# A change to a kernel

A Trainium2 kernel in Tile. Each change is traced through the code before it is run; then its result is given, and at the end why.

## The inputs

From the reference program:

~~~python
kernel_name = 'mk_xattn_seq_d2_seqx_r2_eb1a96'
~~~

The reference program's inputs, by name, type and shape:

~~~text
x: float32 [4, 1024, 1024]
ctx_2048: float32 [4, 64, 1024]
mask_Bx1xSxS2_ff0: float32 [4, 1, 1024, 64]
mask_BxS2_bf1: bool [4, 64]
L0_xattn_Wq: float32 [1024, 1024]
L0_xattn_bq: float32 [1024]
L0_xattn_Wk: float32 [1024, 256]
L0_xattn_bk: float32 [256]
L0_xattn_Wv: float32 [1024, 256]
L0_xattn_bv: float32 [256]
L0_xattn_Wo: float32 [1024, 1024]
L0_xattn_bo: float32 [1024]
L0_xattn_gamma: float32 [1024]
L0_xattn_beta: float32 [1024]
L1_xattn_Wq: float32 [1024, 1024]
L1_xattn_Wk: float32 [1024, 1024]
L1_xattn_Wv: float32 [1024, 1024]
L1_xattn_Wo: float32 [1024, 1024]
L1_xattn_ln_gamma: float32 [1024]
L1_xattn_ln_beta: float32 [1024]
L1_xattn_gate: float32 [1]
~~~

## The kernel

This version passes the check below.

~~~python
from contextlib import ExitStack
import concourse.bass as bass
import concourse.tile as tile
from concourse import mybir
from concourse.masks import make_identity
from concourse._compat import with_exitstack
F32 = mybir.dt.float32
U8 = mybir.dt.uint8
AF = mybir.ActivationFunctionType
ALU = mybir.AluOpType
AX = mybir.AxisListType
P = 128
H = 1024
KC = H // P
HK = KC // 2
HW = H // 2
B = 4
L = 1024
S = 64
NTOK = B * L
SUB = 8
TB = SUB * P
HT = TB // 2
NSUB = NTOK // P
NBLK = NTOK // TB
NPAIR = NSUB // 2
Q = 32
NQ = P // Q
QW = H // NQ
PPB = NPAIR // B
SCALE0 = 1.0 / 32.0**0.5
SCALE1 = 64.0**-0.5
EPS0 = 1e-6
EPS1 = 1e-5
MASKED = -3.0e38
LEAST_MAX = -1.0e38
@with_exitstack
def tile_two_cross_attentions(
    ctx: ExitStack,
    tc: tile.TileContext,
    x: bass.AP,
    cx: bass.AP,
    mask0: bass.AP,
    mask1: bass.AP,
    wq0: bass.AP,
    bq0: bass.AP,
    wk0: bass.AP,
    bk0: bass.AP,
    wv0: bass.AP,
    bv0: bass.AP,
    wo0: bass.AP,
    bo0: bass.AP,
    gamma0: bass.AP,
    beta0: bass.AP,
    wq1: bass.AP,
    wk1: bass.AP,
    wv1: bass.AP,
    wo1: bass.AP,
    gamma1: bass.AP,
    beta1: bass.AP,
    gate: bass.AP,
    y: bass.AP,
):
    nc = tc.nc
    def sub_ap(t):
        return slice(t * P, (t + 1) * P)
    const = ctx.enter_context(tc.tile_pool(name="const", bufs=1))
    dram = ctx.enter_context(tc.tile_pool(name="dram", bufs=1, space=bass.MemoryType.DRAM))
    wpool = ctx.enter_context(tc.tile_pool(name="weights", bufs=7))
    small = ctx.enter_context(tc.tile_pool(name="small", bufs=4))
    ps_wx = ctx.enter_context(tc.tile_pool(name="ps_wx", bufs=4, space=bass.MemoryType.PSUM))
    ps_one = ctx.enter_context(tc.tile_pool(name="ps_one", bufs=2, space=bass.MemoryType.PSUM))
    ps_big = ctx.enter_context(tc.tile_pool(name="ps_big", bufs=1, space=bass.MemoryType.PSUM))
    def big():
        return ps_big.tile([P, 1024], F32, tag="big", name="big")
    def one():
        return ps_one.tile([P, 512], F32, tag="one", name="one")
    def wx():
        return ps_wx.tile([P, 512], F32, tag="wx", name="wx")
    x1 = [dram.tile([2 * P, H], F32, tag=f"x1_{t}", name=f"x1_{t}") for t in range(NPAIR)]
    p1 = [dram.tile([2 * P, H], F32, tag=f"p1_{t}", name=f"p1_{t}") for t in range(NPAIR)]
    xTd = {t: dram.tile([P, KC, TB], F32, tag=f"xT_{t}", name=f"xTd_{t}") for t in range(2, NBLK)}
    oTd = [dram.tile([P, KC, 2 * P], F32, tag=f"oT_{t}", name=f"oTd_{t}") for t in range(NPAIR)]
    qTd = [dram.tile([P, KC, TB], F32, tag=f"qT_{t}", name=f"qTd_{t}") for t in range(NBLK)]
    v0d = dram.tile([B * S, 256], F32, tag="v0d", name="v0d")
    kTd = dram.tile([P, KC, B * S], F32, tag="kTd", name="kTd")
    vTd = dram.tile([P, KC, B * S], F32, tag="vTd", name="vTd")
    ad = dram.tile([B, H, H], F32, tag="ad", name="ad")
    bd = dram.tile([B, H, H], F32, tag="bd", name="bd")
    def open_pool(stack, name, bufs, side="left"):
        return stack.enter_context(tc.tile_pool(name=name, bufs=bufs, side=side, reuse_waits="tile"))
    def new_block(tag, name):
        return wpool.tile([P, HK, HW], F32, tag=tag, name=name)
    def block_of(w, i, j, tag, name, turned=False):
        t = new_block(tag, name)
        cols = slice(j * HW, (j + 1) * HW)
        if turned:
            rows = w.rearrange("(a k j) o -> a j k o", a=NQ, j=Q)
            for a in range(NQ):
                nc.sync.dma_start(
                    out=t[a * Q : (a + 1) * Q], in_=rows[a, :, i * HK : (i + 1) * HK, cols]
                )
        else:
            nc.sync.dma_start(
                out=t, in_=w[i * HW : (i + 1) * HW, cols].rearrange("(k p) o -> p k o", p=P)
            )
        return t
    def left_weight(w, tag, name):
        r = {"A11": block_of(w, 0, 0, tag, f"{name}_A11", True)}
        r["S2"] = new_block(tag, f"{name}_S2")
        r["S3"] = block_of(w, 0, 1, tag, f"{name}_A21", True)
        r["S1"] = new_block(tag, f"{name}_S1")
        r["S4"] = new_block(tag, f"{name}_S4")
        r["A22"] = block_of(w, 1, 1, tag, f"{name}_A22", True)
        r["A12"] = block_of(w, 1, 0, tag, f"{name}_A12", True)
        tt = nc.vector.tensor_tensor
        return r, [
            lambda: tt(r["S1"], r["S3"], r["A22"], ALU.add),
            lambda: tt(r["S3"], r["A11"], r["S3"], ALU.subtract),
            lambda: tt(r["S2"], r["S1"], r["A11"], ALU.subtract),
            lambda: tt(r["S4"], r["A12"], r["S2"], ALU.subtract),
        ]
    def right_sums(r):
        tt = nc.vector.tensor_tensor
        return [
            lambda: tt(r["T1"], r["T1"], r["B11"], ALU.subtract),
            lambda: tt(r["T2"], r["B22"], r["T1"], ALU.subtract),
            lambda: tt(r["T3"], r["T2"], r["B11"], ALU.subtract),
            lambda: tt(r["N4"], r["B21"], r["T2"], ALU.subtract),
        ]
    def right_weight(w, tag, name, turned=False):
        r = {"B11": block_of(w, 0, 0, tag, f"{name}_B11", turned)}
        r["T1"] = block_of(w, 0, 1, tag, f"{name}_B12", turned)
        r["B22"] = block_of(w, 1, 1, tag, f"{name}_B22", turned)
        r["B21"] = block_of(w, 1, 0, tag, f"{name}_B21", turned)
        for n in ("T3", "T2", "N4"):
            r[n] = new_block(tag, f"{name}_{n}")
        return r, right_sums(r)
    def run(steps):
        for s in steps:
            s()
    attention = ExitStack()
    kv0pool = open_pool(attention, "kv0", 1, "right")
    rows_cm = ExitStack()
    xpool = open_pool(rows_cm, "xrows", 4, "right")
    stpool = open_pool(rows_cm, "xturned", 2, "right")
    scratch_cm = ExitStack()
    scratch = open_pool(scratch_cm, "scratch", 1)
    cnat = []
    for i in range(2):
        t = scratch.tile([P, H], F32, tag="cnat", name=f"ctx_{i}", bufs=2)
        nc.sync.dma_start(out=t, in_=cx[i * P : (i + 1) * P, :])
        cnat.append(t)
    wkv0 = []
    for w, n in ((wk0, "wk0"), (wv0, "wv0")):
        t = wpool.tile([P, KC, 256], F32, tag="wb", name=n)
        nc.sync.dma_start(out=t, in_=w.rearrange("(k p) o -> p k o", p=P))
        wkv0.append(t)
    def constant(ap, shape, name, dt=F32, pool=const):
        t = pool.tile(shape, dt, tag=name, name=name)
        nc.sync.dma_start(out=t, in_=ap)
        return t
    bk_sb = constant(bk0, [P, 2], "bk")
    bv_sb = constant(bv0.partition_broadcast(P), [P, 256], "bv", F32, scratch)
    bq_sb = constant(bq0, [P, KC], "bq")
    gamma1_sb = constant(gamma1, [P, KC], "gamma1")
    beta1_sb = constant(beta1, [P, KC], "beta1")
    mask1_sb = constant(mask1.partition_broadcast(P), [P, B, S], "mask1", U8)
    gate_sb = constant(gate.partition_broadcast(P), [P, 1], "gate")
    w1k = {(i, j): block_of(wk1, i, j, "wb", f"wk1_{i}{j}") for j in range(2) for i in range(2)}
    w1v = {(i, j): block_of(wv1, i, j, "wb", f"wv1_{i}{j}") for j in range(2) for i in range(2)}
    w_q, w_q_sums = left_weight(wq0, "wa", "wq0")
    def load_quarters(t, rows, queue=nc.sync):
        v = rows.rearrange("(u i) (a w) -> a i u w", i=Q, a=NQ)
        for a in range(NQ):
            queue.dma_start(out=t[a * Q : (a + 1) * Q], in_=v[a])
    def pair_rows(blk, i):
        if blk is None:
            return None
        xq = xpool.tile([P, 2 * NQ, QW], F32, tag="x", name=f"xq{blk}_{i}")
        at = blk * TB + i * 2 * P
        load_quarters(xq, x[at : at + 2 * P, :])
        return xq
    later = [(blk, i) for blk in xTd for i in range(4)]
    order = [(0, i) for i in range(4)] + later + [(1, i) for i in range(4)] + [(None, 0)] * 3
    ahead = [pair_rows(*order.pop(0)) for _ in range(3)]
    def next_rows():
        ahead.append(pair_rows(*order.pop(0)))
        return ahead.pop(0)
    ident = const.tile([P, P], F32, tag="ident", name="ident")
    make_identity(nc, ident)
    key_bias = const.tile([P, B, S], F32, tag="kbias", name="key_bias")
    nc.vector.tensor_copy(key_bias, mask1_sb)
    nc.vector.tensor_scalar(key_bias, key_bias, 1.0, -MASKED, ALU.subtract, ALU.mult)
    def normalize_steps(t, eps, name, late=False):
        st = small.tile([P, 2, 6], F32, tag="st", name=f"st_{name}")
        mv = small.tile([P, 2], F32, tag="mv", name=f"mv_{name}")
        rstd = small.tile([P, 1], F32, tag="rstd", name=f"rstd_{name}")
        def stats(i):
            r = nc.vector.bn_stats(st[:, i, :], t[:, i * 512 : (i + 1) * 512])
            if late:
                tc.keep_in_program_order(r)
        def deviation():
            nc.vector.bn_aggr(mv, st.rearrange("p a b -> p (a b)"))
            nc.vector.tensor_scalar(rstd, mv[:, 1:2], eps, None, ALU.add)
            nc.scalar.activation(rstd, rstd, AF.Sqrt)
        def scale():
            nc.vector.reciprocal(rstd, rstd)
            nc.vector.tensor_scalar(t, t, mv[:, 0:1], rstd, ALU.subtract, ALU.mult)
        return [lambda: stats(0), lambda: stats(1), deviation, scale]
    def transpose_ctx(layer):
        ct = scratch.tile([P, KC, B * S], F32, tag="ct", name=f"ctxT{layer}", bufs=2)
        for k in range(KC):
            ps = one() if k % 2 else wx()
            for i in range(2):
                nc.tensor.transpose(ps[:, i * P : (i + 1) * P], cnat[i][:, sub_ap(k)], ident)
            if layer == 0 and k % 2:
                nc.scalar.copy(ct[:, k, :], ps[:, 0:256])
            elif layer == 0:
                nc.vector.tensor_copy(ct[:, k, :], ps[:, 0:256])
            else:
                nc.vector.tensor_scalar(
                    ct[:, k, :], ps[:, 0:256], gamma1_sb[:, k : k + 1], beta1_sb[:, k : k + 1],
                    ALU.mult, ALU.add,
                )
        return ct
    kv0 = kv0pool.tile([P, 2048], F32, tag="kv0", name="kv0")
    nc.gpsimd.memset(kv0, 0.0)
    k0bd = kv0[:, 0:1024].rearrange("p (b c n) -> p b c n", b=B, c=2)
    v0bd = kv0[:, 1024:2048].rearrange("p (b c i n) -> p b c i n", b=B, c=2, i=2)
    ct = transpose_ctx(0)
    for c in range(2):
        ps = one()
        for k in range(KC):
            nc.tensor.matmul(
                ps[:, 0:256], wkv0[0][:, k, sub_ap(c)], ct[:, k, :], start=(k == 0), stop=(k == KC - 1)
            )
        for j in range(4):
            q = slice(j * 32, (j + 1) * 32)
            nc.vector.tensor_scalar(
                k0bd[q, :, c, (j % 2) * S : (j % 2 + 1) * S], ps[q, 0:256].rearrange("p (b s) -> p b s", b=B),
                bk_sb[q, c : c + 1], None, ALU.add,
            )
    for i in range(2):
        run(normalize_steps(cnat[i], EPS1, f"ctx{i}", True))
    for bb in range(2):
        ps = one()
        for k in range(KC):
            nc.tensor.matmul(
                ps[:, 0:256], ct[:, k, sub_ap(bb)], wkv0[1][:, k, :],
                start=(k == 0), stop=(k == KC - 1),
            )
        v = scratch.tile([P, 256], F32, tag="v0", name=f"v0_{bb}", bufs=2)
        nc.vector.tensor_tensor(v, ps[:, 0:256], bv_sb, ALU.add)
        nc.sync.dma_start(out=v0d[sub_ap(bb), :], in_=v)
    for e in range(2):
        for i in range(2):
            j = 2 * i + e
            for c in range(2):
                at = c * P + j * 32
                nc.sync.dma_start(
                    out=v0bd[e * S : (e + 1) * S, :, c, i, e * 32 : (e + 1) * 32],
                    in_=v0d[:, at : at + 32].rearrange("(b s) d -> s b d", b=B),
                )
    ct = transpose_ctx(1)
    kv1 = []
    for w, dst, n in ((w1k, kTd, "k1"), (w1v, vTd, "v1")):
        kvT = stpool.tile([P, KC, B * S], F32, tag="st", name=n)
        for c in range(KC):
            ps = one() if c % 2 else wx()
            for k in range(KC):
                nc.tensor.matmul(
                    ps[:, 0:256], w[k // HK, c // HK][:, k % HK, sub_ap(c % HK)], ct[:, k, :],
                    start=(k == 0), stop=(k == KC - 1),
                )
            nc.scalar.copy(kvT[:, c, :], ps[:, 0:256])
        kv1.append((dst, kvT))
    tanh_gate = const.tile([P, 1], F32, tag="tanh", name="tanh_gate")
    nc.scalar.activation(tanh_gate, gate_sb, AF.Tanh)
    run(w_q_sums)
    def two():
        b = big()
        return [b[:, 0:512], b[:, 512:1024]]
    def turn(nat, dst, banks=None):
        for h in range(2):
            ps = banks[h] if banks else one()
            for k in range(HK):
                nc.tensor.transpose(ps[:, sub_ap(k)], nat[:, sub_ap(h * HK + k)], ident)
            nc.scalar.copy(dst(h), ps.rearrange("p (k l) -> p k l", k=HK))
    def turn_quarters(t, dst, ks):
        k0, k1 = ks
        nc.vector.transpose(
            dst.rearrange("p k (u i) -> p k u i", i=Q),
            t[:, :, k0 * Q : k1 * Q].rearrange("p u (k j) -> p k u j", j=Q),
        )
    def left_out(o, pool, name):
        a11, a21 = o[:, 0:HK, 0:P], o[:, 0:HK, P : 2 * P]
        a12, a22 = o[:, HK:KC, 0:P], o[:, HK:KC, P : 2 * P]
        s = {n: pool.tile([P, HK, P], F32, tag=n, name=f"{n}_{name}") for n in ("S1", "S2", "S4")}
        nc.vector.tensor_tensor(s["S1"], a21, a22, ALU.add)
        nc.vector.tensor_tensor(s["S2"], s["S1"], a11, ALU.subtract)
        nc.vector.tensor_tensor(a21, a11, a21, ALU.subtract)
        nc.vector.tensor_tensor(s["S4"], a12, s["S2"], ALU.subtract)
        return {"A11": a11, "A12": a12, "A22": a22, "S3": a21, **s}
    def project(a, w, r, fill, bias=None):
        fresh = set()
        def product(bank, s, m, first, last):
            for k in range(HK):
                nc.tensor.matmul(
                    bank, a[s][:, k, :], w[m][:, k, :],
                    start=first and k == 0, stop=last and k == HK - 1, skip_group_check=True,
                )
        def add(u, n, bank):
            at = r[u][:, n * 512 : (n + 1) * 512]
            if bias is None or (u, n) in fresh:
                nc.vector.tensor_tensor(at, bank, at, ALU.add)
            else:
                fresh.add((u, n))
                at = at.rearrange("p (h s) -> p h s", s=S)
                nc.vector.tensor_tensor(
                    at, bank.rearrange("p (h s) -> p h s", s=S),
                    bias.unsqueeze(1).to_broadcast([P, 512 // S, S]), ALU.add,
                )
        share = -(-len(fill) // 7)
        def others():
            for _ in range(min(share, len(fill))):
                fill.pop(0)()
        X, V = wx(), wx()
        product(X, "A11", "B11", True, False)
        add(0, 0, X)
        others()
        product(X, "S2", "T2", False, False)
        add(1, 0, X)
        others()
        product(V, "S3", "T3", True, False)
        add(1, 1, V)
        others()
        product(X, "S1", "T1", False, False)
        add(1, 1, X)
        others()
        product(X, "S4", "B22", False, True)
        add(0, 1, X)
        others()
        product(V, "A22", "N4", False, True)
        add(1, 0, V)
        others()
        W = wx()
        product(W, "A12", "B21", True, True)
        add(0, 0, W)
        others()
    def softmax_front(s, floor, name):
        mx = small.tile([P, 16], F32, tag="mx", name=f"mx_{name}")
        def largest():
            nc.vector.tensor_reduce(mx, s, AX.X, ALU.max)
            if floor:
                nc.vector.tensor_scalar(mx, mx, LEAST_MAX, None, ALU.max)
        def powers():
            nc.vector.tensor_tensor(s, s, mx.unsqueeze(2).to_broadcast([P, 16, S]), ALU.subtract)
            nc.scalar.activation(s, s, AF.Exp)
        return [largest, powers]
    def softmax_back(s, name, by_chunk=None):
        sm = small.tile([P, 16], F32, tag="sm", name=f"sm_{name}")
        def total():
            nc.vector.tensor_reduce(sm, s, AX.X, ALU.add)
            nc.vector.reciprocal(sm, sm)
        def divide():
            if by_chunk is None:
                nc.vector.tensor_tensor(s, s, sm.unsqueeze(2).to_broadcast([P, 16, S]), ALU.mult)
                return
            for a in range(NQ):
                h = slice(a * 4, (a + 1) * 4)
                nc.vector.tensor_tensor(
                    by_chunk.rearrange("p (c e a j) -> p a c e j", e=2, a=NQ, j=Q)[:, a],
                    s[:, h].rearrange("p c (e j) -> p c e j", e=2),
                    sm[:, h].unsqueeze(2).unsqueeze(3).to_broadcast([P, 4, 2, Q]),
                    ALU.mult,
                )
        return [total, divide]
    scratch_cm.close()
    queries_cm = ExitStack()
    etmp = open_pool(queries_cm, "etmp", 2)
    def rows0(blk):
        r = {
            n: new_block("wb", f"x{n}_{blk}") for n in ("B11", "B21", "T1", "B22", "T3", "T2", "N4")
        }
        taken = []
        def load(n):
            h, u = {"B11": (0, 0), "T1": (0, 1), "B22": (1, 1), "B21": (1, 0)}[n]
            nc.sync.dma_start(
                out=r[n], in_=xTd[blk][:, h * HK : (h + 1) * HK, u * HT : (u + 1) * HT]
            )
        def fill(n):
            h, u = {"B11": (0, 0), "T1": (0, 1), "B22": (1, 1), "B21": (1, 0)}[n]
            for i in range(2):
                if len(taken) <= 2 * u + i:
                    taken.append(next_rows())
                turn_quarters(
                    taken[2 * u + i], r[n][:, :, i * 2 * P : (i + 1) * 2 * P],
                    (h * HK, (h + 1) * HK),
                )
        f = load if blk in xTd else fill
        sums = right_sums(r)
        def b22():
            f("B22")
            run(sums[:3])
        def b21():
            f("B21")
            sums[3]()
        return r, {21: lambda: f("B11"), 24: lambda: f("T1"), 25: b22, 27: b21}
    def store_turned(blk, i):
        xq = next_rows()
        st = stpool.tile([P, KC, 2 * P], F32, tag="st", name=f"st{blk}_{i}")
        for h in range(2):
            turn_quarters(xq, st[:, h * HK : (h + 1) * HK, :], (h * HK, (h + 1) * HK))
        nc.sync.dma_start(out=xTd[blk][:, :, i * 2 * P : (i + 1) * 2 * P], in_=st)
    def query_steps(blk, rows):
        tmp = {}
        def product(bank, a, b, i, first, last):
            for k in range(HK):
                nc.tensor.matmul(
                    bank, w_q[a][:, k, sub_ap(i)], rows[b][:, k, :],
                    start=first and k == 0, stop=last and k == HK - 1, skip_group_check=True,
                )
        def keep(name, bank, i, h):
            t = tmp[name] = etmp.tile([P, HT], F32, tag=name, name=f"{name}_{blk}_{i}")
            m = h * HK + i
            nc.scalar.activation(t, bank, AF.Identity, bias=bq_sb[:, m : m + 1])
        def put(name, i, h, u):
            nc.sync.dma_start(out=qTd[blk][:, h * HK + i, u * HT : (u + 1) * HT], in_=tmp[name])
        def add(name, bank, i, h, u):
            nc.vector.tensor_tensor(tmp[name], bank, tmp[name], ALU.add)
            put(name, i, h, u)
        def p1(i):
            X = tmp["X"] = wx()
            product(X, "A11", "B11", i, True, False)
            keep("e", X, i, 0)
        def p2(i):
            W = wx()
            product(W, "A12", "B21", i, True, True)
            add("e", W, i, 0, 0)
        def p6(i):
            product(tmp["X"], "S2", "T2", i, False, False)
            keep("z", tmp["X"], i, 1)
        def p7(i):
            V = tmp["V"] = wx()
            product(V, "S3", "T3", i, True, False)
        def p5(i):
            product(tmp["X"], "S1", "T1", i, False, False)
            keep("u", tmp["X"], i, 1)
            add("u", tmp["V"], i, 1, 1)
        def p4(i):
            product(tmp["V"], "A22", "N4", i, False, True)
            add("z", tmp["V"], i, 1, 0)
        def p3(i):
            product(tmp["X"], "S4", "B22", i, False, True)
            keep("f", tmp["X"], i, 0)
            put("f", i, 0, 1)
        return [lambda i=i, p=p: p(i) for i in range(HK) for p in (p1, p6, p7, p5, p3, p4, p2)]
    probs = {}
    def attend0(t):
        b = t * P // L
        q = qpool.tile([P, KC, P], F32, tag="q", name=f"q0_{t}")
        nc.sync.dma_start(out=q, in_=qTd[t // SUB][:, :, sub_ap(t % SUB)])
        m = small.tile([P, S], F32, tag="m0", name=f"m0_{t}")
        nc.sync.dma_start(out=m, in_=mask0[sub_ap(t), :])
        def front(c):
            ps = big()
            for g in range(4):
                for i in range(2):
                    on, at = slice(i * 64, (i + 1) * 64), i * 512 + g * P
                    nc.tensor.matmul(
                        ps[:, at : at + P], q[on, c * 4 + g, :], k0bd[on, b, c, :],
                        start=True, stop=True,
                    )
            s = probs[t, c] = spool.tile([P, 16, S], F32, tag="s", name=f"s0_{t}_{c}")
            nc.vector.scalar_tensor_tensor(
                s, ps.rearrange("p (h s) -> p h s", h=16), SCALE0,
                m.unsqueeze(1).to_broadcast([P, 16, S]), ALU.mult, ALU.add,
            )
            run(softmax_front(s, False, f"0_{t}_{c}"))
        def back(c):
            run(softmax_back(probs[t, c], f"0_{t}_{c}"))
        return front, back
    def outputs0(t):
        b = t * P // L
        oT = opool.tile([P, KC, P], F32, tag="oT", name=f"oT0_{t}")
        pTs = {}
        def flip(c):
            p = probs.pop((t, c)).rearrange("p h s -> p (h s)")
            pT = pTs[c] = ppool.tile([P, 2, 512], F32, tag="pT", name=f"pT0_{t}_{c}")
            for i in range(2):
                ps = one()
                for g in range(4):
                    at = i * 512 + g * P
                    nc.tensor.transpose(ps[:, sub_ap(g)], p[:, at : at + P], ident)
                nc.scalar.copy(pT[:, i, :], ps)
        def values(c):
            ps = one()
            for i in range(2):
                nc.tensor.matmul(
                    ps[i * 64 : (i + 1) * 64, :], v0bd[:, b, c, i, :], pTs[c][:, i, :],
                    start=True, stop=True,
                )
            nc.scalar.copy(oT[:, c * 4 : (c + 1) * 4, :].rearrange("p g l -> p (g l)"), ps)
            if c == 1:
                nc.sync.dma_start(out=oTd[t // 2][:, :, sub_ap(t % 2)], in_=oT)
        return flip, values
    def mix(t, others):
        front, back = attend0(t)
        o = iter(others)
        def other():
            step = next(o, None)
            if step:
                step()
        front(0)
        other()
        front(1)
        back(0)
        other()
        if t:
            flip, values = outputs0(t - 1)
            flip(0)
        back(1)
        other()
        if t:
            flip(1)
        other()
        if t:
            values(0)
            values(1)
        for step in o:
            step()
    rows, fills = rows0(0)
    run(fills.values())
    steps = query_steps(0, rows)
    rows, fills = rows0(1)
    for n, step in enumerate(steps):
        step()
        if n % 5 in (0, 3) and later:
            store_turned(*later.pop(0))
        if n == 2:
            for dst, kvT in kv1:
                nc.sync.dma_start(out=dst, in_=kvT)
        if n in fills:
            fills[n]()
    rows_cm.close()
    qpool = open_pool(attention, "q0", 2, "right")
    spool = open_pool(attention, "scores", 4, "right")
    ppool = open_pool(attention, "probsT", 3, "right")
    opool = open_pool(attention, "outT", 2, "right")
    for blk in range(NBLK - 1):
        steps = query_steps(blk + 1, rows)
        if blk + 2 < NBLK:
            rows, fills = rows0(blk + 2)
            def both(n, fills=fills, steps=steps):
                steps[n]()
                if n in fills:
                    fills[n]()
            steps = [lambda n=n: both(n) for n in range(28)]
        for i in range(SUB):
            lo, hi = i * 7 // 2, (i + 1) * 7 // 2
            mix(blk * SUB + i, steps[lo:hi] if i < SUB - 1 else steps[lo:])
    queries_cm.close()
    fold_cm = ExitStack()
    fold = open_pool(fold_cm, "fold", 1)
    early_cm = ExitStack()
    early = open_pool(early_cm, "early", 1)
    def chunk(w, k, name):
        t = wpool.tile([P, H], F32, tag="wb", name=f"{name}_{k}")
        nc.sync.dma_start(out=t, in_=w[sub_ap(k), :])
        return t
    def folded_queries(kT, wch, k):
        wT = wpool.tile([P, KC, P], F32, tag="wb", name=f"wq1T_{k}")
        st = [wpool.tile([P, B, 512], F32, tag="wb", name=f"a_{k}_{n}") for n in range(2)]
        def first():
            turn(wch, lambda h: wT[:, h * HK : (h + 1) * HK, :])
        def heads(cc):
            banks = [wx(), wx()]
            for c2 in range(2):
                c = 2 * cc + c2
                for e in range(2):
                    q = slice(e * S, (e + 1) * S)
                    nc.tensor.matmul(
                        banks[e][:, c2 * 256 : (c2 + 1) * 256], wT[q, c, :], kT[q, c, :],
                        start=True, stop=True,
                    )
            at = st[cc // 2].rearrange("p b (c e s) -> p c e b s", e=2, s=S)
            for e in range(2):
                for c2 in range(2):
                    nc.scalar.activation(
                        at[:, (cc % 2) * 2 + c2, e],
                        banks[e][:, c2 * 256 : (c2 + 1) * 256].rearrange("p (b s) -> p b s", b=B),
                        AF.Copy, scale=SCALE1,
                    )
            if cc % 2:
                n = cc // 2
                nc.sync.dma_start(
                    out=ad[:, sub_ap(k), n * 512 : (n + 1) * 512].rearrange("b p o -> p b o"), in_=st[n]
                )
        return [first] + [lambda cc=cc: heads(cc) for cc in range(4)]
    def folded_values(vT, wch, c):
        def keys(bp):
            st = wpool.tile([P, 2, H], F32, tag="wb", name=f"b_{c}_{bp}")
            for n in range(2):
                banks = two() if n else [one(), one()]
                for e in range(2):
                    q = slice(e * S, (e + 1) * S)
                    nc.tensor.matmul(
                        banks[e], vT[q, c, sub_ap(bp)], wch[q, n * 512 : (n + 1) * 512],
                        start=True, stop=True,
                    )
                for e in range(2):
                    nc.scalar.activation(
                        st[:, e, n * 512 : (n + 1) * 512], banks[e], AF.Copy, scale=tanh_gate[:, 0:1]
                    )
            for b2 in range(2):
                nc.sync.dma_start(
                    out=bd[bp * 2 + b2, sub_ap(c), :].rearrange("(e s) o -> s e o", e=2),
                    in_=st[b2 * S : (b2 + 1) * S],
                )
        return [lambda bp=bp: keys(bp) for bp in range(2)]
    def load_outputs(pair):
        o = (o2pool if pair else early).tile([P, KC, 2 * P], F32, tag="o2", name=f"o2_{pair}")
        nc.sync.dma_start(out=o, in_=oTd[pair])
        r = []
        for u in range(2):
            t = pair * 2 + u
            ru = (rpool.tile([P, H], F32, tag="r", name=f"r_{t}") if pair
                  else early.tile([P, H], F32, tag="r", name=f"r_{t}", bufs=2))
            nc.sync.dma_start(out=ru, in_=x[sub_ap(t), :])
            nc.gpsimd.tensor_tensor(ru, ru, bo_sb, ALU.add)
            r.append(ru)
        return o, r
    kT = fold.tile([P, KC, B * S], F32, tag="kvT", name="kT")
    nc.sync.dma_start(out=kT, in_=kTd)
    wch = chunk(wq1, 0, "wq1")
    w_o, w_o_sums = right_weight(wo0, "wa", "wo0")
    bo_sb = constant(bo0.partition_broadcast(P), [P, H], "bo", F32, fold)
    for i in range(SUB):
        ahead = chunk(wq1, i + 1, "wq1") if i + 1 < KC else None
        mix((NBLK - 1) * SUB + i, folded_queries(kT, wch, i))
        wch = ahead
        if i == 3:
            run(w_o_sums)
        if i == 5:
            first_outputs = load_outputs(0)
    flip, values = outputs0(NSUB - 1)
    for part in (flip, values):
        for c in range(2):
            part(c)
    attention.close()
    last_cm = ExitStack()
    inner = ExitStack()
    lpool = open_pool(inner, "left", 1, "right")
    o2pool = open_pool(inner, "o2", 2, "right")
    stage = ExitStack()
    rpool = open_pool(stage, "res", 6, "right")
    c2 = open_pool(stage, "const2", 1, "right")
    gamma0_sb, beta0_sb = (
        constant(ap.partition_broadcast(P), [P, H], n, F32, c2)
        for ap, n in ((gamma0, "gamma0"), (beta0, "beta0"))
    )
    vT = fold.tile([P, KC, B * S], F32, tag="kvT", name="vT")
    nc.sync.dma_start(out=vT, in_=vTd)
    def close_rows(pair, r):
        def last(u):
            t = pair * 2 + u
            nc.gpsimd.tensor_tensor(r[u], r[u], gamma0_sb, ALU.mult)
            nc.gpsimd.tensor_tensor(r[u], r[u], beta0_sb, ALU.add)
            nc.sync.dma_start(out=x1[pair][sub_ap(u), :], in_=r[u])
        steps = []
        for u in range(2):
            steps += normalize_steps(r[u], EPS0, f"0_{pair * 2 + u}") + [lambda u=u: last(u)]
        return steps
    lefts = {}
    def load_x1(pair):
        xq = xqpool.tile([P, 2 * NQ, QW], F32, tag="xq", name=f"xq1_{pair}")
        load_quarters(xq, x1[pair])
        return xq
    def turn_x1(pair, xq, pool=None, tag="xT"):
        xT = (pool or xTpool).tile([P, KC, 2 * P], F32, tag=tag, name=f"xT_{pair}")
        def half(h):
            turn_quarters(xq, xT[:, h * HK : (h + 1) * HK, :], (h * HK, (h + 1) * HK))
        def blocks():
            lefts[pair] = left_out(xT, lpool if pool else lxpool, f"x_{pair}")
        return [lambda: half(0), lambda: half(1), blocks]
    fill = []
    ahead = first_outputs
    wch = chunk(wo1, 0, "wo1")
    for pair in range(NPAIR):
        o, r = ahead
        a = left_out(o, lpool, f"0_{pair}")
        if pair + 1 < NPAIR:
            ahead = load_outputs(pair + 1)
        if pair < KC:
            ahead_w = chunk(wo1, pair + 1, "wo1") if pair + 1 < KC else None
            fill += folded_values(vT, wch, pair)
            wch = ahead_w
        if pair == KC + 1:
            w_a, w_a_sums = right_weight(ad[0], "wb", "a0", True)
        if pair in (NPAIR - 3, NPAIR - 2):
            fill += w_a_sums[0:2] if pair == NPAIR - 3 else w_a_sums[2:4]
        if pair == 2:
            early_cm.close()
            xTpool = open_pool(last_cm, "x1T", 1)
            lxpool = open_pool(last_cm, "leftx", 1)
            xqpool = open_pool(last_cm, "x1q", 1)
        if pair == NPAIR - 4:
            xq = load_x1(1)
        if pair == NPAIR - 3:
            fill += turn_x1(1, xq)
        project(a, w_o, r, fill)
        fill = close_rows(pair, r)
        if pair == NPAIR - 2:
            xq = load_x1(0)
            turned = turn_x1(0, xq, o2pool, "o2")
            fill += turned[:2]
    w_b, w_b_sums = right_weight(bd[0], "wa", "b0", True)
    turned[2]()
    xq = load_x1(2)
    run(fill)
    stage.close()
    spool = open_pool(last_cm, "scores1", 4)
    pqpool = open_pool(last_cm, "p1q", 1)
    scores = {}
    def score(pair, fill):
        if pair:
            s = [spool.tile([P, H], F32, tag="s", name=f"s1_{pair}_{u}") for u in range(2)]
        else:
            both = o2pool.tile([P, 2, H], F32, tag="o2", name="s1_0")
            s = [both[:, u] for u in range(2)]
        project(lefts.pop(pair), w_a, s, fill, key_bias[:, pair // PPB, :])
        scores[pair] = [su.rearrange("p (h s) -> p h s", s=S) for su in s]
    def softmax1(pair):
        s = scores[pair]
        steps = []
        if pair in (0, NPAIR - 1):
            at_once[pair] = pqpool.tile([P, 2, H], F32, tag="pq", name=f"pn_{pair}")
        for u in range(2):
            steps += softmax_front(s[u], True, f"1_{pair}_{u}")
        for u in range(2):
            total, divide = softmax_back(
                s[u], f"1_{pair}_{u}", at_once[pair][:, u] if pair in at_once else None
            )
            def end(u=u, total=total, divide=divide):
                total()
                divide()
                if pair not in at_once:
                    nc.scalar.dma_start(
                        out=p1[pair][sub_ap(u), :], in_=s[u].rearrange("p h s -> p (h s)")
                    )
            steps.append(end)
        return steps
    def new_pT(pair):
        return ppool.tile([P, KC, 2 * P], F32, tag="pT", name=f"pT1_{pair}")
    def turn_at_once(pair):
        pT = new_pT(pair)
        del scores[pair]
        for u in range(2):
            turn(
                at_once[pair][:, u], lambda h: pT[:, h * HK : (h + 1) * HK, sub_ap(u)],
                two() if u else None,
            )
        return left_out(pT, lppool, f"p_{pair}")
    probs1 = {}
    at_once = {}
    def turn_p(pair):
        scores.pop(pair)
        pq = pqpool.tile([P, 2 * NQ, QW], F32, tag="pq", name=f"pq_{pair}")
        load_quarters(pq, p1[pair], nc.scalar)
        pT = new_pT(pair)
        def half(h):
            turn_quarters(pq, pT[:, h * HK : (h + 1) * HK, :], (h * HK, (h + 1) * HK))
        def blocks():
            probs1[pair] = left_out(pT, lppool, f"p_{pair}")
        return [lambda: half(0), lambda: half(1), blocks]
    score(0, [])
    score(1, softmax1(0) + w_b_sums)
    inner.close()
    ppool = open_pool(last_cm, "probsT1", 1, "right")
    lppool = open_pool(last_cm, "leftp", 1, "right")
    rpool = open_pool(last_cm, "res1", 4, "right")
    probs1[0] = turn_at_once(0)
    for pair in range(NPAIR):
        r = []
        for u in range(2):
            ru = rpool.tile([P, H], F32, tag="r", name=f"r1_{pair}_{u}")
            nc.sync.dma_start(out=ru, in_=x1[pair][sub_ap(u), :])
            r.append(ru)
        fill = []
        if pair + 2 < NPAIR:
            fill += turn_x1(pair + 2, xq)
        if pair + 1 < NPAIR:
            fill += softmax1(pair + 1)
        if (pair + 2) % PPB == 0 and pair + 2 < NPAIR:
            b = (pair + 2) // PPB
            w_a, w_a_sums = right_weight(ad[b], "wb", f"a{b}", True)
            fill += w_a_sums
        project(probs1.pop(pair), w_b, r, fill)
        if (pair + 1) % PPB == 0 and pair + 1 < NPAIR:
            b = (pair + 1) // PPB
            w_b, w_b_sums = right_weight(bd[b], "wa", f"b{b}", True)
        else:
            w_b_sums = []
        for u in range(2):
            nc.sync.dma_start(out=y[(pair * 2 + u) * P : (pair * 2 + u + 1) * P, :], in_=r[u])
        if pair + 3 < NPAIR:
            xq = load_x1(pair + 3)
        if pair + 2 < NPAIR:
            score(pair + 2, w_b_sums[:3] + turn_p(pair + 1) + w_b_sums[3:])
        elif pair + 1 < NPAIR:
            probs1[pair + 1] = turn_at_once(pair + 1)
    last_cm.close()
    fold_cm.close()
def kernel(**inputs):
    import numpy as np
    import concourse.bacc as bacc
    from concourse.bass_utils import run_bass_kernel_spmd
    given = {k: np.asarray(v) for k, v in inputs.items()}
    def heads0(a, axis):
        shape = a.shape
        a = a.reshape(*shape[:axis], 2, 4, 4, 32, *shape[axis + 1 :])
        return np.swapaxes(a, axis + 1, axis + 2).reshape(shape)
    def columns(a):
        return a.reshape(-1, P).T
    ins = {
        "x": given["x"].reshape(NTOK, H),
        "ctx": given["ctx_2048"].reshape(B * S, H),
        "mask0": given["mask_Bx1xSxS2_ff0"].reshape(NTOK, S),
        "mask1": given["mask_BxS2_bf1"],
        "wq0": heads0(given["L0_xattn_Wq"], 1),
        "bq0": columns(heads0(given["L0_xattn_bq"], 0)),
        "wk0": given["L0_xattn_Wk"],
        "bk0": columns(given["L0_xattn_bk"]),
        "wv0": given["L0_xattn_Wv"],
        "bv0": given["L0_xattn_bv"],
        "wo0": heads0(given["L0_xattn_Wo"], 0),
        "bo0": given["L0_xattn_bo"],
        "gamma0": given["L0_xattn_gamma"],
        "beta0": given["L0_xattn_beta"],
        "wq1": given["L1_xattn_Wq"].T,
        "wk1": given["L1_xattn_Wk"].T,
        "wv1": given["L1_xattn_Wv"].T,
        "wo1": given["L1_xattn_Wo"].T,
        "gamma1": columns(given["L1_xattn_ln_gamma"]),
        "beta1": columns(given["L1_xattn_ln_beta"]),
        "gate": given["L1_xattn_gate"],
    }
    nc = bacc.Bacc("TRN2", target_bir_lowering=False, num_devices=1)
    arrays, args = {}, []
    for name, a in ins.items():
        a = np.ascontiguousarray(a)
        arrays[f"in_{name}_dram"] = a
        args.append(
            nc.dram_tensor(f"in_{name}_dram", a.shape, mybir.dt.from_np(a.dtype), kind="ExternalInput").ap()
        )
    args.append(nc.dram_tensor("out_dram", (NTOK, H), F32, kind="ExternalOutput").ap())
    with tile.TileContext(nc) as tc:
        tile_two_cross_attentions(tc, *args)
    r = run_bass_kernel_spmd(nc, [arrays], core_ids=[0])
    return r.results[0]["out_dram"].reshape(B, L, H)
~~~

## The check

Each version is built for the chip and then run in the instruction-level simulator with its race detector on. The run must end, and the outputs must be finite and agree with the reference within bounds. A version can fail by a data race, a semaphore race, a deadlock, NaN or inf, wrong values, a read of memory that it has not written, or a refusal by the build. The simulator fills memory that was never written with NaN and refuses most reads of bytes that still belong to an earlier tile. Tile gives a tile its slot at its first write; tiles of one tag take their slots in the order in which the code first writes them, while other ready work may be reordered; a deadlock over slots is found when the kernel is built. The race detector takes semaphore waits and drains, with what follows from them, as order. Queue order serves between TensorE's matmuls and transposes, except in the row-tile case below; on another engine it does not order a compute instruction's write after an earlier compute instruction's read, whatever the distance. It also counts as data races, when nothing orders them, two engines on one PSUM bank and 32-partition quadrant, reads included; two matmuls from different row tiles of one tiling mode into one bank and quadrant; and two Pool instructions in which different Q7 cores both read or both write the same 16 partitions, the cores being counted from each operand's start partition. A wait on an engine's compute instruction covers its earlier compute instructions. Most reads of SBUF or PSUM bytes last written under another tensor's name are refused, padding included.

## Change 1, to the kernel above

~~~diff
--- before.py
+++ after.py
@@ -302,7 +302,7 @@
         nc.vector.tensor_tensor(a21, a11, a21, ALU.subtract)
         nc.vector.tensor_tensor(s["S4"], a12, s["S2"], ALU.subtract)
         return {"A11": a11, "A12": a12, "A22": a22, "S3": a21, **s}
-    def project(a, w, r, fill, bias=None):
+    def project(a, w, r, fill, bias=None, tail=None):
         fresh = set()
         def product(bank, s, m, first, last):
             for k in range(HK):
@@ -341,6 +341,8 @@
         product(X, "S4", "B22", False, True)
         add(0, 1, X)
         others()
+        if tail:
+            tail()
         product(V, "A22", "N4", False, True)
         add(1, 0, V)
         others()
@@ -412,7 +414,7 @@
         st = stpool.tile([P, KC, 2 * P], F32, tag="st", name=f"st{blk}_{i}")
         for h in range(2):
             turn_quarters(xq, st[:, h * HK : (h + 1) * HK, :], (h * HK, (h + 1) * HK))
-        nc.sync.dma_start(out=xTd[blk][:, :, i * 2 * P : (i + 1) * 2 * P], in_=st)
+        nc.scalar.dma_start(out=xTd[blk][:, :, i * 2 * P : (i + 1) * 2 * P], in_=st)
     def query_steps(blk, rows):
         tmp = {}
         def product(bank, a, b, i, first, last):
@@ -685,13 +687,13 @@
             lefts[pair] = left_out(xT, lpool if pool else lxpool, f"x_{pair}")
         return [lambda: half(0), lambda: half(1), blocks]
     fill = []
-    ahead = first_outputs
+    ahead_o, ahead_r = first_outputs
+    ahead_a = left_out(ahead_o, lpool, "0_0")
     wch = chunk(wo1, 0, "wo1")
     for pair in range(NPAIR):
-        o, r = ahead
-        a = left_out(o, lpool, f"0_{pair}")
+        r, a = ahead_r, ahead_a
         if pair + 1 < NPAIR:
-            ahead = load_outputs(pair + 1)
+            ahead_o, ahead_r = load_outputs(pair + 1)
         if pair < KC:
             ahead_w = chunk(wo1, pair + 1, "wo1") if pair + 1 < KC else None
             fill += folded_values(vT, wch, pair)
@@ -709,14 +711,19 @@
             xq = load_x1(1)
         if pair == NPAIR - 3:
             fill += turn_x1(1, xq)
-        project(a, w_o, r, fill)
+        def tail():
+            nonlocal ahead_a
+            if pair + 1 < NPAIR:
+                ahead_a = left_out(ahead_o, lpool, f"0_{pair + 1}")
+            else:
+                turned[2]()
+        project(a, w_o, r, fill, tail=tail)
         fill = close_rows(pair, r)
         if pair == NPAIR - 2:
             xq = load_x1(0)
             turned = turn_x1(0, xq, o2pool, "o2")
-            fill += turned[:2]
+            fill = turned[:2] + fill
     w_b, w_b_sums = right_weight(bd[0], "wa", "b0", True)
-    turned[2]()
     xq = load_x1(2)
     run(fill)
     stage.close()
~~~

### Trace

1. The diff, hunk by hunk.
- `project` gains a `tail=None` parameter.
- `tail()` runs after `product(X, "S4", ...)`, `add(0, 1, X)` and the fifth `others()`, before `product(V, "A22", ...)`. It names no bank itself.
- `store_turned` sends its `st` to `xTd[blk]` from `nc.scalar`, no longer `nc.sync`.
- `ahead` becomes `ahead_o, ahead_r`. The first `left_out(..., lpool, "0_0")` moves before the loop, and later ones come from `ahead_a`. The `lpool` tags are S1, S2, S4, with one buffer each.
- `tail` builds the left operand of pair+1, or calls `turned[2]()` at pair 15. At pair 14 the two halves go in front of the `close_rows` steps, and the later `turned[2]()` is removed.

2. Python names. `nonlocal ahead_a` needs a binding in the enclosing function, and `ahead_a = left_out(ahead_o, lpool, "0_0")` gives one. `pair`, `ahead_o` and `turned` are read when `tail` is called, inside the same iteration. At pair 15 `turned` exists from pair 14. The old `ahead` is still the closure variable of `next_rows`, whose calls all lie earlier. The `score` and final-loop calls of `project` leave `tail` as None. Names are sound.

3. The scalar DMA. Is it legal, and is its data ordered? SBUF to DRAM, F32 on both sides, no cast: the Trainium skill on DMA lets SP and ACT issue plain copies. The source is written by `nc.vector.transpose`, and the destination is later read by `in_=xTd[blk][...]` on sync. Sharing a queue would not have ordered that pair anyway, since the skill says only the completion semaphore does. Both ends are Tile tiles, so the dependency and its semaphore are generated from the accesses.

4. Slots around that DMA. `stpool` has two `st` slots, first held by `k1` and `v1`. `store_turned` at n=0 needs the slot of `k1`, whose last reader is the `out=dst, in_=kvT` DMA traced at n=2. Could the new queue close a loop? The chain is: ACT store, DVE turn, sync DMA of `kvT`, ACT `scalar.copy(kvT...)` traced earlier. The kv DMA waits for nothing behind the ACT store. It is ready once its copies are done and may be ordered ahead of the blocked turn. For the next tiles, the third turn waits for the first store on ACT, whose input is already turned. The chain only goes backward. When `rows_cm` closes, the right-side space passes to `q0` and the others, with waits on the tiles' accessors, the ACT DMAs now among them.

5. First trips of the reordered left operand. Before pair 0, `left_out(o2_0)` writes S1, S2, S4 and changes a21 in place. `o2_0` was filled by `out=o, in_=oTd[pair]` in `load_outputs(0)`, and `lpool` is already open. In iteration 0, `load_outputs(1)` writes `o2_1` in `o2pool`. `project` reads A11, S2, S3, S1, S4, and then `tail` writes the new S1, S2, S4.
Does a product traced after the tail still need the old ones? The remaining products are `"A22"` and `"A12"`, both views of `o`, not of `lpool`. So every reader of the three old tiles is traced before their replacements. With one buffer each, the first write of S1 "0_1" waits for matmuls that come earlier. No cycle arises. S3 is a21 of `o2_1` itself, a different tile from `o2_0`, so A12 and A22 are untouched.

6. Middle trip, pair 7. `o2_8` takes the slot of `o2_6`, whose last reader was the `"A12"` product of `project(6)`. It is loaded at the top of iteration 7, and the tail then reads it. Two `o2` tiles are live, matching `bufs=2`; turning `o2_8` early creates no third. The residual tile for `project(7)` is `r = ahead_r`, bound before `ahead_r` is reassigned, so rows match pair 7. `a = ahead_a` was set in the tail of pair 6 from `ahead_o` of pair 7. The indices agree. The tail also sits between two accumulating products on V, but it issues only SBUF vector work: V's bank and its bits are left alone.

7. Pair 2 closes `early`. Its tiles are `o2_0`, `r_0` and `r_1`. Their last uses are `project(0)` and `close_rows(0)`, the latter consumed as fill in `project(1)`. Moving `left_out` of pair 2 into iteration 1 touches only `o2pool`. The order holds.

8. Pair 14 and 15. After `project(14)`, `fill` is two turn halves plus ten `close_rows` steps: 12 entries, share 2. The first `others()` of `project(15)` pops both halves. Five calls pop ten entries before the tail. Would `turned[2]()` find unwritten halves of `xT`? Both halves were traced at the first call, so `left_out(xT, lpool, "x_0")` reads written data. With the old concatenation they would have stood at places 11 and 12, after the tail; the new order puts them at 1 and 2, which closes the question.

9. Slots at the end. `xT_0` has tag `o2`: the live tiles are `o2_14` and `o2_15`. It takes the slot of `o2_14`, whose last matmul is in `project(14)`. `tail` at 14 has already read only `o2_15`. The `lpool` tiles "x_0" replace "0_15" after its S4 product. Then `s1_0` takes the slot of `o2_15`, freed by the last product of `project(15)`, while `xT_0` stays live for `score(0)`. `[P, 2, H]` and `[P, KC, 256]` are both 2048 elements a row.

10. `xq` has one buffer: `xq1_1` is consumed by the fill of `project(13)`, `xq1_0` by the fill of `project(15)`, and `load_x1(2)` follows. `x1[0]` was stored in the fill of pair 1. The ten `close_rows(14)` steps still drain: seven calls of 2 cover 12. `close_rows(15)` runs by `run(fill)` before `stage.close()`, and `lefts[0]` is set before `score(0, [])`.

11. Engine legality and space: the moved operations are the same vector SBUF operations on full-partition tiles, with the same tags, so no pool grows.

12. Weighing. The riskiest new access is the in-place reuse of single-buffered S1/S2/S4 from inside `project`; it is closed by the tail standing after `product(X, "S4", "B22", ...)`. The second, reading `xT` at pair 15, is closed by `fill = turned[:2] + fill`. No fault was met on the printed lines, so a pass is the forecast.

Verdict before the run: it passes the check (chance of passing: 93 in 100).

### Result

The version passed the check.

## Why change 1 passed

A near version read memory that it had not written, or went out of bounds:

~~~text
RuntimeError: Attempt to read data for sbuf tensor xT_0_5959 (id: 783) accessed memory that's potentially conflicting with
  - o2_14_5782 (line 625, id: 754)
~~~

From that version to this one:

~~~diff
--- before.py
+++ after.py
@@ -723,5 +723,5 @@
             xq = load_x1(0)
             turned = turn_x1(0, xq, o2pool, "o2")
-            fill += turned[:2]
+            fill = turned[:2] + fill
     w_b, w_b_sums = right_weight(bd[0], "wa", "b0", True)
     xq = load_x1(2)
~~~

The change moves `turned[2]()` from after the loop into the tail of `project(15)`, where its `left_out` reads the whole of `xT_0`. That is the most fragile new read, because the two halves that write `xT_0` are themselves fill steps of the same `project`.

At pair 15 the fill holds 2 halves and 10 `close_rows` steps, 12 in all. `share = -(-len(fill) // 7)` is 2, and five `others()` calls precede the tail, so 10 steps are issued before it. With `fill = turned[:2] + fill` the halves are entries 1 and 2 and go out in the first call.

The near version's `fill += turned[:2]` put them at 11 and 12, popped by the sixth call, after the tail. `left_out` then read `xT_0` before any write. `xT_0` shares tag `o2` with `o2_14`, and the message reports exactly this: a read of `xT_0_5959` over bytes of `o2_14_5782`.

The rule that decides it is the check's: most reads of SBUF or PSUM bytes, this one among them, must follow the write of those bytes under that tensor's name. Tile orders conflicting accesses by the traced order and cannot move a later-traced write of these bytes ahead of the read. The `lpool` tiles are safe too: `tail()` follows `product(X, "S4", "B22", ...)`, and the remaining products read only A22 and A12.

On a chip. No chip run of this version is shown, and a pass in the simulator leaves that open.

The trace in hindsight. The forecast was right. Step 8 decided it: 12 entries, share 2, ten popped before the tail, the halves first. It also placed the old concatenation's halves at 11 and 12, which is the near version's failure. Step 9 gave `xT_0` the slot of `o2_14`, which the message confirms. Step 7 is loose in one sentence: the moved `left_out` of pair 2 touches not only `o2pool` but also writes S1, S2 and S4 in `lpool`; neither pool is `early`, so its conclusion stands. The result settles, for the simulator, the ACT-issued `store_turned` doubt of steps 3 and 4 and the single-buffer reuse of step 5. No step rested on left-out lines.

To carry over. When a consumer is moved inside a routine that also drains a list of deferred producer steps, count how many entries are popped before the consumer and check that every step writing its operand is among them.
